# Both dense layers and the output product of the last supertile: pairwise semaphore counts, and one output path for every supertile

A Trainium2 kernel in raw Bass, reviewed for correctness before it was run.

## The reference

~~~python
import numpy as np
import jax
import jax.numpy as jnp
def _softmax(x, axis=-1):
    return jax.nn.softmax(x, axis=axis)
def _gelu(x):
    return jax.nn.gelu(x, approximate=True)
def _silu(x):
    return jax.nn.silu(x)
def _sigmoid(x):
    return jax.nn.sigmoid(x)
def _layernorm(x, axis=-1, eps=1e-05):
    m = jnp.mean(x, axis=axis, keepdims=True)
    v = jnp.var(x, axis=axis, keepdims=True)
    return (x - m) / jnp.sqrt(v + eps)
def _scatter_add(tgt, idx, src, axis=0):
    return tgt.at[idx].add(src)
def _segment_sum(src, seg, n):
    return jax.ops.segment_sum(src, seg, n)
kernel_name = 'mk_dlrm_tower_d1_rec_r8_695d39'
def setup_inputs(seed: int=0):
    np.random.seed(seed)
    _w = jnp.asarray
    def _rec_inputs():
        import jax
        import jax.numpy as jnp
        _tk = jax.random.key(seed)
        ids = jnp.stack([jax.random.randint(jax.random.fold_in(_tk, 200 + f), (2048,), 0, v, jnp.int32) for f, v in enumerate([1000, 1250, 1250, 1000, 12500, 125000, 1250, 12500, 1250, 1000, 1250, 12500, 1000, 12500, 12500, 12500, 1000, 12500, 12500, 1000, 1250, 1000, 1000, 1000, 1250, 1000])], axis=1)
        tbl_0 = 0.05 * jax.random.normal(jax.random.fold_in(_tk, 500 + 0), (1000, 128), jnp.float32)
        tbl_1 = 0.05 * jax.random.normal(jax.random.fold_in(_tk, 500 + 1), (1250, 128), jnp.float32)
        tbl_2 = 0.05 * jax.random.normal(jax.random.fold_in(_tk, 500 + 2), (1250, 128), jnp.float32)
        tbl_3 = 0.05 * jax.random.normal(jax.random.fold_in(_tk, 500 + 3), (1000, 128), jnp.float32)
        tbl_4 = 0.05 * jax.random.normal(jax.random.fold_in(_tk, 500 + 4), (12500, 128), jnp.float32)
        tbl_5 = 0.05 * jax.random.normal(jax.random.fold_in(_tk, 500 + 5), (125000, 128), jnp.float32)
        tbl_6 = 0.05 * jax.random.normal(jax.random.fold_in(_tk, 500 + 6), (1250, 128), jnp.float32)
        tbl_7 = 0.05 * jax.random.normal(jax.random.fold_in(_tk, 500 + 7), (12500, 128), jnp.float32)
        tbl_8 = 0.05 * jax.random.normal(jax.random.fold_in(_tk, 500 + 8), (1250, 128), jnp.float32)
        tbl_9 = 0.05 * jax.random.normal(jax.random.fold_in(_tk, 500 + 9), (1000, 128), jnp.float32)
        tbl_10 = 0.05 * jax.random.normal(jax.random.fold_in(_tk, 500 + 10), (1250, 128), jnp.float32)
        tbl_11 = 0.05 * jax.random.normal(jax.random.fold_in(_tk, 500 + 11), (12500, 128), jnp.float32)
        tbl_12 = 0.05 * jax.random.normal(jax.random.fold_in(_tk, 500 + 12), (1000, 128), jnp.float32)
        tbl_13 = 0.05 * jax.random.normal(jax.random.fold_in(_tk, 500 + 13), (12500, 128), jnp.float32)
        tbl_14 = 0.05 * jax.random.normal(jax.random.fold_in(_tk, 500 + 14), (12500, 128), jnp.float32)
        tbl_15 = 0.05 * jax.random.normal(jax.random.fold_in(_tk, 500 + 15), (12500, 128), jnp.float32)
        tbl_16 = 0.05 * jax.random.normal(jax.random.fold_in(_tk, 500 + 16), (1000, 128), jnp.float32)
        tbl_17 = 0.05 * jax.random.normal(jax.random.fold_in(_tk, 500 + 17), (12500, 128), jnp.float32)
        tbl_18 = 0.05 * jax.random.normal(jax.random.fold_in(_tk, 500 + 18), (12500, 128), jnp.float32)
        tbl_19 = 0.05 * jax.random.normal(jax.random.fold_in(_tk, 500 + 19), (1000, 128), jnp.float32)
        tbl_20 = 0.05 * jax.random.normal(jax.random.fold_in(_tk, 500 + 20), (1250, 128), jnp.float32)
        tbl_21 = 0.05 * jax.random.normal(jax.random.fold_in(_tk, 500 + 21), (1000, 128), jnp.float32)
        tbl_22 = 0.05 * jax.random.normal(jax.random.fold_in(_tk, 500 + 22), (1000, 128), jnp.float32)
        tbl_23 = 0.05 * jax.random.normal(jax.random.fold_in(_tk, 500 + 23), (1000, 128), jnp.float32)
        tbl_24 = 0.05 * jax.random.normal(jax.random.fold_in(_tk, 500 + 24), (1250, 128), jnp.float32)
        tbl_25 = 0.05 * jax.random.normal(jax.random.fold_in(_tk, 500 + 25), (1000, 128), jnp.float32)
        _rk = jax.random.fold_in(_tk, 7)
        r_dense_features = -0.000520686 + 1.00062 * jax.random.normal(jax.random.fold_in(_rk, 101), (2048, 128), jnp.float32)
        W_top1 = 0.0405887 * jax.random.normal(jax.random.fold_in(_tk, 801), (607, 512), jnp.float32)
        W_top2 = 0.0441942 * jax.random.normal(jax.random.fold_in(_tk, 802), (512, 256), jnp.float32)
        W_top3 = 0.0625 * jax.random.normal(jax.random.fold_in(_tk, 803), (256, 1), jnp.float32)
        b_top1 = jnp.zeros((512,), jnp.float32)
        b_top2 = jnp.zeros((256,), jnp.float32)
        return (r_dense_features, ids, tbl_0, tbl_1, tbl_2, tbl_3, tbl_4, tbl_5, tbl_6, tbl_7, tbl_8, tbl_9, tbl_10, tbl_11, tbl_12, tbl_13, tbl_14, tbl_15, tbl_16, tbl_17, tbl_18, tbl_19, tbl_20, tbl_21, tbl_22, tbl_23, tbl_24, tbl_25, W_top1, b_top1, W_top2, b_top2, W_top3)
    r_dense_features, ids, tbl_0, tbl_1, tbl_2, tbl_3, tbl_4, tbl_5, tbl_6, tbl_7, tbl_8, tbl_9, tbl_10, tbl_11, tbl_12, tbl_13, tbl_14, tbl_15, tbl_16, tbl_17, tbl_18, tbl_19, tbl_20, tbl_21, tbl_22, tbl_23, tbl_24, tbl_25, W_top1, b_top1, W_top2, b_top2, W_top3 = _rec_inputs()
    def _L0_rec_setup():
        import jax, jax.numpy as jnp
        import numpy as np
        F = 26
        B, D = (2048, 128)
        _IU0, _IU1 = np.triu_indices(F + 1, k=1)
        _IU0 = jnp.asarray(_IU0)
        _IU1 = jnp.asarray(_IU1)
        key = jax.random.key(seed)
        k1, k2 = jax.random.split(key)
        dense_features = jax.random.normal(k1, (B, D), dtype=jnp.float32)
        sparse_features = jax.random.normal(k2, (B, F, D), dtype=jnp.float32)
        return {'dense_features': dense_features, 'sparse_features': sparse_features}
    _L0_rec_all = _L0_rec_setup()
    _L0_rec_in = {k: v for k, v in _L0_rec_all.items() if k in ()}
    del _L0_rec_all
    return {'r_dense_features': r_dense_features, 'ids': ids, 'tbl_0': tbl_0, 'tbl_1': tbl_1, 'tbl_2': tbl_2, 'tbl_3': tbl_3, 'tbl_4': tbl_4, 'tbl_5': tbl_5, 'tbl_6': tbl_6, 'tbl_7': tbl_7, 'tbl_8': tbl_8, 'tbl_9': tbl_9, 'tbl_10': tbl_10, 'tbl_11': tbl_11, 'tbl_12': tbl_12, 'tbl_13': tbl_13, 'tbl_14': tbl_14, 'tbl_15': tbl_15, 'tbl_16': tbl_16, 'tbl_17': tbl_17, 'tbl_18': tbl_18, 'tbl_19': tbl_19, 'tbl_20': tbl_20, 'tbl_21': tbl_21, 'tbl_22': tbl_22, 'tbl_23': tbl_23, 'tbl_24': tbl_24, 'tbl_25': tbl_25, 'W_top1': W_top1, 'b_top1': b_top1, 'W_top2': W_top2, 'b_top2': b_top2, 'W_top3': W_top3}
def reference(r_dense_features, ids, tbl_0, tbl_1, tbl_2, tbl_3, tbl_4, tbl_5, tbl_6, tbl_7, tbl_8, tbl_9, tbl_10, tbl_11, tbl_12, tbl_13, tbl_14, tbl_15, tbl_16, tbl_17, tbl_18, tbl_19, tbl_20, tbl_21, tbl_22, tbl_23, tbl_24, tbl_25, W_top1, b_top1, W_top2, b_top2, W_top3):
    import jax
    import jax.numpy as jnp
    def _L0_rec_ref(dense_features, sparse_features):
        import jax, jax.numpy as jnp
        import numpy as np
        F = 26
        B, D = (2048, 128)
        _IU0, _IU1 = np.triu_indices(F + 1, k=1)
        _IU0 = jnp.asarray(_IU0)
        _IU1 = jnp.asarray(_IU1)
        combined = jnp.concatenate([dense_features[:, None, :], sparse_features], axis=1)
        interactions = jnp.einsum('bfd,bgd->bfg', combined, combined)
        interactions_flat = interactions[:, _IU0, _IU1]
        return jnp.concatenate([dense_features, interactions_flat], axis=1)
    e = jnp.stack([tbl_0[ids[:, 0]], tbl_1[ids[:, 1]], tbl_2[ids[:, 2]], tbl_3[ids[:, 3]], tbl_4[ids[:, 4]], tbl_5[ids[:, 5]], tbl_6[ids[:, 6]], tbl_7[ids[:, 7]], tbl_8[ids[:, 8]], tbl_9[ids[:, 9]], tbl_10[ids[:, 10]], tbl_11[ids[:, 11]], tbl_12[ids[:, 12]], tbl_13[ids[:, 13]], tbl_14[ids[:, 14]], tbl_15[ids[:, 15]], tbl_16[ids[:, 16]], tbl_17[ids[:, 17]], tbl_18[ids[:, 18]], tbl_19[ids[:, 19]], tbl_20[ids[:, 20]], tbl_21[ids[:, 21]], tbl_22[ids[:, 22]], tbl_23[ids[:, 23]], tbl_24[ids[:, 24]], tbl_25[ids[:, 25]]], axis=1)
    z = _L0_rec_ref(r_dense_features, e)
    z = z.reshape(z.shape[0], -1)
    h = jnp.concatenate([z, r_dense_features], axis=1)
    h = jnp.maximum(h @ W_top1 + b_top1, 0.0)
    h = jnp.maximum(h @ W_top2 + b_top2, 0.0)
    y = h @ W_top3
    return y
_drawn_inputs = setup_inputs
def setup_inputs(seed=0):
    import zlib
    import numpy as np
    out = dict(_drawn_inputs(seed))
    spreads = {'b_top1': (0.0, 0.1), 'b_top2': (0.0, 0.1)}
    factors = {}
    for name, (base, spread) in spreads.items():
        noise = np.random.default_rng([zlib.crc32(name.encode()), seed]).standard_normal(out[name].shape)
        drawn = base * np.exp(spread * noise) if base else spread * noise
        out[name] = jnp.asarray(drawn.astype(out[name].dtype))
    for name, factor in factors.items():
        out[name] = (out[name] * factor).astype(out[name].dtype)
    return out
~~~

## The kernel before

This version passed the check below.

~~~python
from contextlib import ExitStack
import concourse.bass as bass
from concourse import mybir
BATCH, FIELDS, DIM = 2048, 26, 128
HOT = [0, 3, 9, 12, 16, 19, 21]
COLD = [f for f in range(FIELDS) if f not in HOT]
HOT_SIZE = 1000
HOT_CHUNKS = 8
HOT_ROWS = HOT_SIZE // HOT_CHUNKS
HOT_BUFFERS = 4
ROWS = FIELDS + 1
PLACES = [0] + [f + 1 for f in COLD] + [f + 1 for f in HOT]
COLD_SLOTS = len(COLD)
PADDED = 32
PAIRS = ROWS * (ROWS - 1) // 2
PAIR_CHUNKS = 3
CHUNK = PAIRS // PAIR_CHUNKS
SUPER = 256
SUPERS = BATCH // SUPER
HALVES = SUPER // 128
QUADS = 4
SIDE = ROWS - 1
STATIONARY = (QUADS - 1) * PADDED + SIDE
GROUPS = SUPER // QUADS
GRAM_CHUNK = 8
GRAM_CHUNKS = GROUPS // GRAM_CHUNK
HALF_CHUNKS = GRAM_CHUNKS // HALVES
HIDDEN1, HIDDEN2 = 512, 256
N1, N2 = HIDDEN1 // 128, HIDDEN2 // 128
COLS_PER_BANK = 8
TURNS = (ROWS - 1 + COLS_PER_BANK - 1) // COLS_PER_BANK
HOT_BANKS = [list(range(k, min(k + 2, len(HOT)))) for k in range(0, len(HOT), 2)]
COLD_BANKS = [list(range(k, min(k + 4, COLD_SLOTS))) for k in range(0, COLD_SLOTS, 4)]
W2_SLOT = 11
N_HOT, N_COLD = len(HOT_BANKS), len(COLD_BANKS)
COLD_TURNS = HALVES * N_COLD
DVE_COLD = COLD_TURNS // 2
ACT_STORES = N_HOT + COLD_TURNS - DVE_COLD
X_BANKS = 2
COLD_PS = [3, 4, 2, 5, 6]
LAST_PS = [0, 1, 7, 3, 2]
LAST_L1_PS = [0, 6, 1, 7]
LATE_BANKS = {8: 1, 9: 2}
TURN_PS = [2, 3, 4, 5]
def gathers_of(bank):
    return len(COLD_BANKS[bank])
def columns_of(turn):
    return [c for c in range(turn * COLS_PER_BANK, (turn + 1) * COLS_PER_BANK) if c < ROWS - 1]
def pair_start(col):
    return col * (ROWS - 1) - col * (col - 1) // 2
def pair_order():
    order = []
    for p in range(ROWS):
        for q in range(p + 1, ROWS):
            low, high = sorted((PLACES[p], PLACES[q]))
            order.append(pair_start(low) + high - low - 1)
    return order
def build(nc, dense, ids, hot_ids, tables, w_dense, w_pairs, w_2, b1, b2, w_3, out):
    f32, f32r, i32 = mybir.dt.float32, mybir.dt.float32r, mybir.dt.int32
    ALU, ACT = mybir.AluOpType, mybir.ActivationFunctionType
    ctx = ExitStack()
    def sb(name, shape, dt=f32):
        return ctx.enter_context(nc.sbuf_tensor(name, shape, dt))
    def sem(name):
        return ctx.enter_context(nc.semaphore(name))
    with ctx:
        ident = sb("ident", [128, 128])
        row_number = sb("row_number", [128, HOT_CHUNKS])
        row_number_int = sb("row_number_int", [128, HOT_CHUNKS], i32)
        index = sb("index", [128, HALVES, COLD_SLOTS], i32)
        cold_rows = sb("cold_rows", [128, HALVES, COLD_SLOTS, DIM])
        dense_rows = sb("dense_rows", [DIM, SUPER])
        hot_index = sb("hot_index", [128, len(HOT), SUPER], i32)
        hot_hi = sb("hot_hi", [HOT_ROWS, len(HOT), HOT_CHUNKS, DIM], f32r)
        hot_lo = sb("hot_lo", [HOT_ROWS, len(HOT), HOT_CHUNKS, DIM], f32r)
        onehot = sb("onehot", [HOT_ROWS, HOT_BUFFERS, HOT_CHUNKS, SUPER], f32r)
        x = sb("x", [DIM, GROUPS, QUADS, PADDED])
        gram = sb("gram", [128, SIDE, GROUPS])
        dense_hi, dense_lo = sb("dense_hi", [DIM, SUPER], f32r), sb("dense_lo", [DIM, SUPER], f32r)
        pairs_hi = sb("pairs_hi", [CHUNK, PAIR_CHUNKS, SUPER], f32r)
        pairs_lo = sb("pairs_lo", [CHUNK, PAIR_CHUNKS, SUPER], f32r)
        hidden = sb("hidden", [128, (N1 + N2) * SUPER])
        h1_hi, h1_lo = sb("h1_hi", [128, N1, SUPER], f32r), sb("h1_lo", [128, N1, SUPER], f32r)
        wd_hi, wd_lo = sb("wd_hi", [DIM, HIDDEN1], f32r), sb("wd_lo", [DIM, HIDDEN1], f32r)
        wp_hi = sb("wp_hi", [CHUNK, PAIR_CHUNKS, HIDDEN1], f32r)
        wp_lo = sb("wp_lo", [CHUNK, PAIR_CHUNKS, HIDDEN1], f32r)
        w2_hi, w2_lo = sb("w2_hi", [128, N1, HIDDEN2], f32r), sb("w2_lo", [128, N1, HIDDEN2], f32r)
        w3_sb = sb("w3_sb", [128, N2])
        bias_1 = sb("bias_1", [128, N1])
        bias_2 = sb("bias_2", [128, N2])
        weighed = sb("weighed", [128, 2, SUPER])
        ones = sb("ones", [128, 1])
        y = sb("y", [128, BATCH // 128])
        table_size = HOT_CHUNKS * DIM
        staged = x[0:HOT_ROWS].rearrange("p j s r -> p (j s r)").rearrange("p (t n) -> p t n", n=table_size)
        wd_staged = hidden[:, 0:2 * HIDDEN1].rearrange("p (t n) -> p t n", t=2)
        wp_staged = hidden[0:CHUNK, 0:PAIR_CHUNKS * HIDDEN1].rearrange("p (c n) -> p c n", c=PAIR_CHUNKS)
        w2_staged = cold_rows[:, HALVES - 1, W2_SLOT:W2_SLOT + N1 * HIDDEN2 // DIM, :]
        w2_staged = w2_staged.rearrange("p r d -> p (r d)").rearrange("p (c n) -> p c n", c=N1)
        pairs = hidden[0:GROUPS, 0:QUADS * PAIRS].rearrange("j (s k) -> j s k", s=QUADS)
        h1 = hidden[:, 0:N1 * SUPER].rearrange("p (n b) -> p n b", n=N1)
        h2 = hidden[:, N1 * SUPER:(N1 + N2) * SUPER].rearrange("p (n b) -> p n b", n=N2)
        ps = ctx.enter_context(nc.psum_tensor("ps", [128, 8, 512], f32))
        ps_m = ps[:, 2:4, :]
        ps_gram = ps[:, 4:8, :].rearrange("p k (q n) -> p (k q) n", n=128)
        ids_loaded = [sem(f"ids_loaded_{h}") for h in range(HALVES)]
        dense_loaded = sem("dense_loaded")
        dense_placed = sem("dense_placed")
        hot_ids_loaded = sem("hot_ids_loaded")
        table_loaded = [sem(f"table_loaded_{t}") for t in range(len(HOT))]
        hi_ready, lo_ready = sem("hi_ready"), sem("lo_ready")
        gathered = [[sem(f"gathered_{h}_{b}") for b in range(N_COLD)] for h in range(HALVES)]
        small_weights_loaded = sem("small_weights_loaded")
        weights_staged = [sem(f"weights_staged_{k}") for k in range(3)]
        wd_summed = sem("wd_summed")
        weights_hi, weights_lo = sem("weights_hi"), sem("weights_lo")
        padding_cleared = sem("padding_cleared")
        cleared = sem("cleared")
        ident_ready = sem("ident_ready")
        numbered = sem("numbered")
        row_number_ready = sem("row_number_ready")
        onehot_ready = sem("onehot_ready")
        hot_read = sem("hot_read")
        cold_turned = sem("cold_turned")
        stored_act, stored_dve = sem("stored_act"), sem("stored_dve")
        dense_split = [sem("dense_split_act"), sem("dense_split_dve")]
        gram_ready = sem("gram_ready")
        gram_stored = sem("gram_stored")
        gram_stored_dve = sem("gram_stored_dve")
        cols_turned = sem("cols_turned")
        cols_stored = [sem("cols_stored_act"), sem("cols_stored_dve")]
        pairs_turned = sem("pairs_turned")
        pairs_split = [sem("pairs_split_act"), sem("pairs_split_dve")]
        l1_ready, l2_ready, l3_ready = sem("l1_ready"), sem("l2_ready"), sem("l3_ready")
        h1_stored = sem("h1_stored")
        h1_split = [sem("h1_split_act"), sem("h1_split_dve")]
        h2_stored = sem("h2_stored")
        weighed_ready = sem("weighed_ready")
        ones_ready = sem("ones_ready")
        y_stored = sem("y_stored")
        y_sent = sem("y_sent")
        def cold_stored(m):
            return m // 2 + 1, (m + 1) // 2
        block = ctx.enter_context(nc.Block())
        @block.sync
        def _(sp):
            def load_ids(h, i):
                sp.dma_start(index[:, h, :], ids[:, h, bass.ds(i, 1), :].rearrange("p o f -> p (o f)")
                             ).then_inc(ids_loaded[h], 16)
            def load_dense(i):
                sp.dma_start(dense_rows[:, :], dense[bass.ds(i, 1), :, :].rearrange("o d b -> (o d) b")
                             ).then_inc(dense_loaded, 16)
            def load_hot_ids(i):
                src = hot_ids[bass.ds(i, 1), :].rearrange("o n -> (o n)").partition_broadcast(128)
                sp.dma_start(hot_index[:, :, :].rearrange("p t b -> p (t b)"), src).then_inc(hot_ids_loaded, 16)
            load_ids(0, 0)
            for t in range(len(HOT)):
                sp.dma_start(staged[:, t, :], tables[HOT[t]].rearrange("(p c) d -> p (c d)", c=HOT_CHUNKS)
                             ).then_inc(table_loaded[t], 16)
                if t == 0:
                    load_hot_ids(0)
            load_ids(1, 0)
            load_dense(0)
            for dst, src in ((w3_sb[:, :], w_3), (bias_1[:, :], b1), (bias_2[:, :], b2)):
                sp.dma_start(dst, src).then_inc(small_weights_loaded, 16)
            sp.dma_start(w2_staged, w_2).then_inc(weights_staged[0], 16)
            sp.dma_start(wd_staged, w_dense).then_inc(weights_staged[1], 16)
            def load_next(i, first):
                for h in range(HALVES):
                    for b in range(N_COLD):
                        sp.wait_ge(gathered[h][b], (i + 1) * gathers_of(b) * 16)
                    sp.nop(nofuse=True)
                    load_ids(h, i + 1)
                    if h == 0:
                        sp.wait_ge(onehot_ready, (i + 1) * len(HOT))
                        sp.nop(nofuse=True)
                        load_hot_ids(i + 1)
                    if first and h == 0:
                        sp.wait_ge(weights_lo, 2)
                        sp.dma_start(wp_staged, w_pairs).then_inc(weights_staged[2], 16)
                    if h == 0:
                        sp.wait_ge(dense_placed, i + 1)
                        sp.wait_ge(dense_split[0], i + 1)
                        sp.wait_ge(dense_split[1], i + 1)
                        sp.nop(nofuse=True)
                        load_dense(i + 1)
            load_next(0, True)
            with sp.Fori(1, SUPERS - 1) as i:
                load_next(i, False)
            sp.wait_ge(y_stored, SUPERS + 1)
            sp.dma_start(out, y[:, :]).then_inc(y_sent, 16)
            sp.wait_ge(y_sent, 16)
        @block.gpsimd
        def _(pool):
            pool.memset(ident[:, :], 0.0).then_inc(cleared, 1)
            pool.iota(row_number_int[:, :], pattern=[[1, HOT_CHUNKS]], base=0,
                      channel_multiplier=HOT_CHUNKS).then_inc(numbered, 1)
            pool.wait_ge(cleared, 1)
            pool.affine_select(out=ident[:, :], in_=ident[:, :], compare_op=ALU.not_equal, fill=1.0,
                               base=0, pattern=[[-1, 128]], channel_multiplier=1).then_inc(ident_ready, 1)
            def gather(i, first):
                for h in range(HALVES):
                    pool.wait_ge(ids_loaded[h], (i + 1) * 16)
                    pool.nop(nofuse=True)
                    for b in range(N_COLD):
                        if not first:
                            pool.wait_ge(cold_turned, i * COLD_TURNS + (h * N_COLD + b + 1 - COLD_TURNS))
                            pool.nop(nofuse=True)
                        for slot in COLD_BANKS[b]:
                            if first and h == HALVES - 1 and slot == W2_SLOT:
                                pool.wait_ge(weights_lo, 1)
                                pool.nop(nofuse=True)
                            pool.indirect_dma_start(
                                cold_rows[:, h, slot, :], None, tables[COLD[slot]],
                                bass.IndirectOffsetOnAxis(ap=index[:, h, slot:slot + 1], axis=0),
                            ).then_inc(gathered[h][b], 16)
            gather(0, True)
            with pool.Fori(1, SUPERS) as i:
                gather(i, False)
        def cold_bank(m, last):
            return (LAST_PS if last and m >= N_COLD else COLD_PS)[m % N_COLD]
        def cold_store(m, last):
            h, b = divmod(m, N_COLD)
            slots = COLD_BANKS[b]
            src = ps[:, cold_bank(m, last), 0:len(slots) * 128].rearrange("d (r b) -> d r b", b=128)
            js = slice(h * GROUPS // HALVES, (h + 1) * GROUPS // HALVES)
            return x[:, js, :, 1 + slots[0]:2 + slots[-1]].rearrange("d j s r -> d r (j s)"), src
        def hot_store(a):
            n, first = len(HOT_BANKS[a]), 1 + COLD_SLOTS + HOT_BANKS[a][0]
            src = ps[:, a % X_BANKS, 0:n * SUPER].rearrange("d (r b) -> d r b", b=SUPER)
            return x[:, :, :, first:first + n].rearrange("d j s r -> d r (j s)"), src
        def gram_copy(c, s):
            at = (c % 2) * GRAM_CHUNK
            src = ps_gram[PADDED * s:PADDED * s + SIDE, at:at + GRAM_CHUNK, s * SIDE:(s + 1) * SIDE]
            dst = gram[PADDED * s:PADDED * s + SIDE, :, c * GRAM_CHUNK:(c + 1) * GRAM_CHUNK]
            return dst.rearrange("g f j -> g j f"), src
        def store_columns(engine, copy, i, t, odd):
            engine.wait_ge(cols_turned, i * TURNS + t + 1)
            for k, f in enumerate(columns_of(t)):
                if k % 2 == odd:
                    n = ROWS - 1 - f
                    at = odd * GROUPS
                    src = ps[at:at + GROUPS, TURN_PS[t], (k // 2) * 128:(k // 2 + 1) * 128]
                    src = src.rearrange("j (s g) -> j s g", s=QUADS)
                    done = copy(pairs[:, :, pair_start(f):pair_start(f) + n], src[:, :, f:SIDE])
            return done
        def l1_out(n, last):
            if last:
                return ps[:, LAST_L1_PS[n], 0:SUPER]
            return ps_m[:, n // 2, (n % 2) * SUPER:(n % 2 + 1) * SUPER]
        last_out = [ps[:, LAST_L1_PS[half], 0:1] for half in range(HALVES)]
        def turned_pairs(part, dst):
            chunks = [0, 1] if part == 0 else [2]
            src = ps_m[0:CHUNK, part, 0:len(chunks) * SUPER].rearrange("p (c s j) -> p c s j", c=len(chunks), s=QUADS)
            return dst[:, chunks[0]:chunks[-1] + 1, :].rearrange("p c (j s) -> p c s j", s=QUADS), src
        weights = ((w2_staged, w2_hi, w2_lo), (wd_staged[:, 0, :], wd_hi, wd_lo), (wp_staged, wp_hi, wp_lo))
        @block.scalar
        def _(act):
            def store_hot(i, a):
                act.wait_ge(hot_read, i * len(HOT) + min(2 * a + 2, len(HOT)))
                act.activation(*hot_store(a), ACT.Copy).then_inc(stored_act, 1)
            def place_dense(i):
                act.wait_ge(dense_loaded, (i + 1) * 16)
                act.activation(x[:, :, :, 0:1].rearrange("d j s r -> d (j s r)"), dense_rows[:, :],
                               ACT.Copy).then_inc(dense_placed, 1)
            def copy(dst, src):
                return act.activation(dst, src, ACT.Copy)
            def supertile(i, first, last):
                def hot(a):
                    if not last:
                        store_hot(i + 1, a)
                def store_cold(banks):
                    for m in banks:
                        if m % 2 == 0:
                            act.wait_ge(cold_turned, i * COLD_TURNS + m + 1)
                            act.activation(*cold_store(m, last), ACT.Copy).then_inc(stored_act, 1)
                store_cold(range(N_COLD))
                if first:
                    for a in range(HOT_BUFFERS // 2, N_HOT):
                        store_hot(0, a)
                    split_high(1)
                act.activation(dense_hi[:, :], dense_rows[:, :], ACT.Copy).then_inc(dense_split[0], 1)
                for h in range(HALVES):
                    if last and h == 0:
                        store_cold(m for m in range(N_COLD, COLD_TURNS) if m not in LATE_BANKS)
                    if not last and h == 1:
                        store_cold(range(N_COLD, COLD_TURNS))
                    for c in range(h * HALF_CHUNKS, (h + 1) * HALF_CHUNKS):
                        act.wait_ge(gram_ready, i * GRAM_CHUNKS + c + 1)
                        for s in range(QUADS // 2 if last else QUADS):
                            done = act.activation(*gram_copy(c, s), ACT.Copy)
                        done.then_inc(gram_stored, 1)
                        if last:
                            store_cold(m for m, after in LATE_BANKS.items() if after == c)
                    if first and h == 0:
                        split_high(2)
                if not last:
                    place_dense(i + 1)
                hot(0)
                if first:
                    act.wait_ge(weights_lo, len(weights))
                for t in range(TURNS):
                    store_columns(act, copy, i, t, 1).then_inc(cols_stored[0], 1)
                hot(1)
                for part in range(2):
                    act.wait_ge(pairs_turned, i * 2 + part + 1)
                    act.activation(*turned_pairs(part, pairs_hi), ACT.Copy).then_inc(pairs_split[0], 1)
                for n in range(N1):
                    if last:
                        act.wait_ge(l1_ready, i * N1 + n + 1)
                    elif n % 2 == 0:
                        act.wait_ge(l1_ready, i * N1 + n + 2)
                    act.activation(h1_hi[:, n, :], l1_out(n, last), ACT.Relu, bias=bias_1[:, n:n + 1]).then_inc(h1_split[0], 1)
                for m in range(N2):
                    act.wait_ge(l2_ready, i * 2 + m + 1)
                    act.activation(h2[:, m, :], ps_m[:, m, 0:SUPER], ACT.Relu,
                                   bias=bias_2[:, m:m + 1]).then_inc(h2_stored, 1)
                hot(2)
                act.wait_ge(l3_ready, i + 1)
                if last:
                    for half in range(HALVES):
                        done = act.activation(y[:, i * HALVES + half:i * HALVES + half + 1], last_out[half], ACT.Copy)
                    done.then_inc(y_stored, 1)
                else:
                    act.activation(y[:, bass.ds(i * HALVES, HALVES)], ps_m[:, 0, 0:HALVES],
                                   ACT.Copy).then_inc(y_stored, 1)
                hot(3)
            def split_high(k):
                staged_w, hi, _ = weights[k]
                if k == 1:
                    act.wait_ge(wd_summed, 1)
                else:
                    act.wait_ge(weights_staged[k], 16)
                act.activation(hi[:], staged_w, ACT.Copy).then_inc(weights_hi, 1)
            act.memzero(y[:, :]).then_inc(y_stored, 1)
            for t in range(len(HOT)):
                act.wait_ge(table_loaded[t], 16)
                act.activation(hot_hi[:, t].rearrange("p c d -> p (c d)"), staged[:, t, :],
                               ACT.Copy).then_inc(hi_ready, 1)
            split_high(0)
            act.wait_ge(lo_ready, len(HOT))
            act.memzero(x[:, :, :, ROWS:PADDED]).then_inc(padding_cleared, 1)
            for a in range(HOT_BUFFERS // 2):
                store_hot(0, a)
            place_dense(0)
            act.wait_ge(small_weights_loaded, 3 * 16)
            supertile(0, True, False)
            with act.Fori(1, SUPERS - 1) as i:
                supertile(i, False, False)
            supertile(SUPERS - 1, False, True)
        @block.vector
        def _(dve):
            def split_low(t):
                dve.wait_ge(hi_ready, t + 1)
                dve.tensor_tensor(hot_lo[:, t].rearrange("p c d -> p (c d)"), staged[:, t, :],
                                  hot_hi[:, t].rearrange("p c d -> p (c d)").bitcast(f32),
                                  ALU.subtract).then_inc(lo_ready, 1)
            def split_low_weights(k):
                staged_w, hi, lo = weights[k]
                dve.wait_ge(weights_hi, k + 1)
                dve.tensor_tensor(lo[:], staged_w, hi[:].bitcast(f32), ALU.subtract).then_inc(weights_lo, 1)
            def make_onehot(i, t, first):
                if t >= HOT_BUFFERS:
                    dve.wait_ge(hot_read, i * len(HOT) + t - HOT_BUFFERS + 1)
                elif not first:
                    last_user = max(u for u in range(len(HOT)) if u % HOT_BUFFERS == t)
                    dve.wait_ge(hot_read, (i - 1) * len(HOT) + last_user + 1)
                for c in range(HOT_CHUNKS):
                    done = dve.tensor_scalar(onehot[:, t % HOT_BUFFERS, c, :], hot_index[0:HOT_ROWS, t, :],
                                             row_number[0:HOT_ROWS, c:c + 1], None, ALU.is_equal)
                done.then_inc(onehot_ready, 1)
            def supertile(i, first, last):
                def onehots(*ts):
                    if not last:
                        for t in ts:
                            make_onehot(i + 1, t, False)
                def next_ids():
                    if not last:
                        dve.wait_ge(hot_ids_loaded, (i + 2) * 16)
                def store_cold(banks):
                    for m in banks:
                        if m % 2:
                            dve.wait_ge(cold_turned, i * COLD_TURNS + m + 1)
                            dve.tensor_copy(*cold_store(m, last)).then_inc(stored_dve, 1)
                def split_dense():
                    dve.wait_ge(dense_split[0], i + 1)
                    dve.tensor_tensor(dense_lo[:, :], dense_rows[:, :], dense_hi[:, :].bitcast(f32),
                                      ALU.subtract).then_inc(dense_split[1], 1)
                if not first:
                    next_ids()
                    onehots(0)
                for h in range(HALVES):
                    store_cold(m for m in range(h * N_COLD, (h + 1) * N_COLD) if not (last and m in LATE_BANKS))
                    if first and h == 0:
                        for t in range(HOT_BUFFERS, len(HOT)):
                            make_onehot(0, t, True)
                        dve.wait_ge(weights_staged[1], 16)
                        dve.tensor_tensor(wd_staged[:, 0, :], wd_staged[:, 0, :], wd_staged[:, 1, :],
                                          ALU.add).then_inc(wd_summed, 1)
                        split_low_weights(0)
                        split_low_weights(1)
                        split_dense()
                        next_ids()
                        onehots(0, 1, 2)
                    elif h == 0:
                        split_dense()
                        onehots(1, 2, 3)
                if first:
                    split_low_weights(2)
                    onehots(3)
                onehots(4, 5)
                if last:
                    for c in range(GRAM_CHUNKS):
                        dve.wait_ge(gram_ready, i * GRAM_CHUNKS + c + 1)
                        for s in range(QUADS // 2, QUADS):
                            done = dve.tensor_copy(*gram_copy(c, s))
                        done.then_inc(gram_stored_dve, 1)
                        store_cold(m for m, after in LATE_BANKS.items() if after == c)
                if first:
                    dve.wait_ge(weights_lo, len(weights))
                for t in range(TURNS):
                    store_columns(dve, dve.tensor_copy, i, t, 0).then_inc(cols_stored[1], 1)
                for part in range(2):
                    dve.wait_ge(pairs_split[0], i * 2 + part + 1)
                    chunks = slice(0, 2) if part == 0 else slice(2, 3)
                    for c in range(PAIR_CHUNKS)[chunks]:
                        at = (c % 2) * SUPER
                        src = ps_m[0:CHUNK, part, at:at + SUPER].rearrange("p (s j) -> p s j", s=QUADS)
                        hi, lo = (v[:, c, :].rearrange("p (j s) -> p s j", s=QUADS) for v in (pairs_hi, pairs_lo))
                        done = dve.tensor_tensor(lo, src, hi.bitcast(f32), ALU.subtract)
                    done.then_inc(pairs_split[1], 1)
                onehots(*range(6, len(HOT)))
                def split_h1(blocks):
                    dve.tensor_tensor(h1_lo[:, blocks, :], h1[:, blocks, :], h1_hi[:, blocks, :].bitcast(f32),
                                      ALU.subtract).then_inc(h1_split[1], 1)
                for n in range(N1):
                    if last:
                        dve.wait_ge(h1_split[0], i * N1 + n + 1)
                    elif n % 2 == 0:
                        dve.wait_ge(h1_split[0], i * N1 + n + 2)
                    dve.tensor_scalar(h1[:, n, :], l1_out(n, last), bias_1[:, n:n + 1], 0.0,
                                      ALU.add, ALU.max).then_inc(h1_stored, 1)
                    if last:
                        dve.wait_ge(h1_stored, i * N1 + n + 1)
                        split_h1(slice(n, n + 1))
                    elif n % 2:
                        dve.wait_ge(h1_stored, i * N1 + n + 1)
                        split_h1(slice(n - 1, n + 1))
                dve.wait_ge(h2_stored, i * N2 + 1)
                dve.tensor_scalar(weighed[:, 0, :], h2[:, 0, :], w3_sb[:, 0:1], None,
                                  ALU.mult).then_inc(weighed_ready, 1)
                if not last:
                    dve.wait_ge(h2_stored, (i + 1) * N2)
                    dve.wait_ge(weighed_ready, i * N2 + 1)
                    dve.scalar_tensor_tensor(weighed[:, 1, :], h2[:, 1, :], w3_sb[:, 1:2], weighed[:, 0, :],
                                             ALU.mult, ALU.add).then_inc(weighed_ready, 1)
            dve.memset(ones[:, :], 1.0).then_inc(ones_ready, 1)
            dve.memset(gram[:, :, :], 0.0).then_inc(padding_cleared, 1)
            dve.wait_ge(numbered, 1)
            dve.tensor_copy(row_number[:, :], row_number_int[:, :]).then_inc(row_number_ready, 1)
            dve.wait_ge(row_number_ready, 1)
            for t in range(len(HOT)):
                split_low(t)
                if t == 0:
                    dve.wait_ge(hot_ids_loaded, 16)
                if t < HOT_BUFFERS:
                    make_onehot(0, t, True)
            dve.wait_ge(lo_ready, len(HOT))
            dve.wait_ge(small_weights_loaded, 3 * 16)
            supertile(0, True, False)
            with dve.Fori(1, SUPERS - 1) as i:
                supertile(i, False, False)
            supertile(SUPERS - 1, False, True)
        @block.tensor
        def _(pe):
            def read_hot(i, t, first):
                if t % 2 == 0:
                    if t // 2 >= X_BANKS:
                        pe.wait_ge(stored_act, i * ACT_STORES + t // 2 - X_BANKS + 1)
                    elif not first:
                        last_user = max(a for a in range(N_HOT) if a % X_BANKS == t // 2)
                        pe.wait_ge(stored_act, (i - 1) * ACT_STORES + last_user + 1)
                if first:
                    pe.wait_ge(lo_ready, t + 1)
                pe.wait_ge(onehot_ready, i * len(HOT) + t + 1)
                o = ps[:, (t // 2) % X_BANKS, (t % 2) * SUPER:(t % 2 + 1) * SUPER]
                for c in range(HOT_CHUNKS):
                    for part in (hot_hi, hot_lo):
                        done = pe.matmul(o, part[:, t, c, :], onehot[:, t % HOT_BUFFERS, c, :],
                                         start=c == 0 and part is hot_hi,
                                         stop=c == HOT_CHUNKS - 1 and part is hot_lo)
                done.then_inc(hot_read, 1)
            def high_products(o, terms, start):
                for k, (w_hi, w_lo, z, _) in enumerate(terms):
                    pe.matmul(o, w_hi, z, start=start and k == 0, stop=False)
                    pe.matmul(o, w_lo, z, start=False, stop=False)
            def low_products(o, terms, stop=True):
                for k, (w_hi, _, _, z_lo) in enumerate(terms):
                    done = pe.matmul(o, w_hi, z_lo, start=False, stop=stop and k == len(terms) - 1)
                return done
            def dense_term(n):
                w = slice(n * 128, (n + 1) * 128)
                return [(wd_hi[:, w], wd_lo[:, w], dense_hi[:, :], dense_lo[:, :])]
            def pair_terms(n):
                w = slice(n * 128, (n + 1) * 128)
                return [(wp_hi[:, c, w], wp_lo[:, c, w], pairs_hi[:, c, :], pairs_lo[:, c, :])
                        for c in range(PAIR_CHUNKS)]
            def early_dense_products(n):
                high_products(l1_out(n, True), dense_term(n), True)
                low_products(l1_out(n, True), dense_term(n), False)
            def supertile(i, first, last):
                def hot(*ts):
                    if not last:
                        for t in ts:
                            read_hot(i + 1, t, False)
                def cold_in_x(m):
                    act_count, dve_count = cold_stored(m)
                    pe.wait_ge(stored_act, i * ACT_STORES + N_HOT + act_count)
                    pe.wait_ge(stored_dve, i * DVE_COLD + dve_count)
                def turn_cold(banks):
                    for m in banks:
                        h, b = divmod(m, N_COLD)
                        bank = cold_bank(m, last)
                        if h == 0 and bank == 2:
                            pe.wait_ge(y_stored, i + 1)
                        if h == 1 and not last and bank in (4, 6):
                            pe.wait_ge(gram_stored, i * GRAM_CHUNKS + HALF_CHUNKS - (bank == 4))
                        if h == 1 and last and b == 0:
                            pe.wait_ge(stored_act, i * ACT_STORES + N_HOT)
                        if h == 1 and last and bank == 3:
                            cold_in_x(N_COLD - 1)
                        pe.wait_ge(gathered[h][b], (i + 1) * gathers_of(b) * 16)
                        for k, slot in enumerate(COLD_BANKS[b]):
                            done = pe.transpose(ps[:, bank, k * 128:(k + 1) * 128], cold_rows[:, h, slot, :],
                                                ident[:, :])
                        done.then_inc(cold_turned, 1)
                turn_cold(range(N_COLD))
                if first:
                    for t in range(HOT_BUFFERS, len(HOT)):
                        read_hot(0, t, True)
                for h in range(HALVES):
                    if last and h == 0:
                        turn_cold(m for m in range(N_COLD, COLD_TURNS) if m not in LATE_BANKS)
                    if not last and h == 1:
                        turn_cold(range(N_COLD, COLD_TURNS))
                    if not (first and h == 0):
                        hot(h)
                    if first:
                        pe.wait_ge(padding_cleared, 2)
                    pe.wait_ge(dense_placed, i + 1)
                    cold_in_x((h + 1) * N_COLD - 1)
                    for c in range(h * HALF_CHUNKS, (h + 1) * HALF_CHUNKS):
                        if last and c == 1:
                            cold_in_x(min(LATE_BANKS) - 1)
                        if c % HALF_CHUNKS >= 2 or (last and h == 1):
                            pe.wait_ge(gram_stored, i * GRAM_CHUNKS + c - 1)
                            if last:
                                pe.wait_ge(gram_stored_dve, c - 1)
                        for q in range(GRAM_CHUNK):
                            j = c * GRAM_CHUNK + q
                            done = pe.matmul(ps_gram[0:STATIONARY, (c % 2) * GRAM_CHUNK + q, 0:QUADS * SIDE],
                                             x[:, j, :, :].rearrange("d s r -> d (s r)")[:, 1:1 + STATIONARY],
                                             x[:, j, :, 0:SIDE], start=True, stop=True)
                        done.then_inc(gram_ready, 1)
                        if last:
                            turn_cold(m for m, after in LATE_BANKS.items() if after == c)
                    if first and h == 0:
                        hot(0)
                hot(2)
                if last:
                    pe.wait_ge(dense_split[1], i + 1)
                    for n in (0, 2):
                        early_dense_products(n)
                pe.wait_ge(gram_stored, (i + 1) * GRAM_CHUNKS)
                if last:
                    pe.wait_ge(gram_stored_dve, GRAM_CHUNKS)
                pe.nop(nofuse=True)
                for t in range(TURNS):
                    for k, f in enumerate(columns_of(t)[::2]):
                        done = pe.transpose(ps[:, TURN_PS[t], k * 128:(k + 1) * 128],
                                            gram[:, f:f + 2, :].rearrange("q f j -> q (f j)"), ident[:, :])
                    done.then_inc(cols_turned, 1)
                hot(3)
                if last:
                    for n in (1, 3):
                        early_dense_products(n)
                pe.wait_ge(cols_stored[0], (i + 1) * TURNS)
                pe.wait_ge(cols_stored[1], (i + 1) * TURNS)
                pe.nop(nofuse=True)
                for c in range(PAIR_CHUNKS):
                    for s in range(QUADS):
                        at = (c % 2) * SUPER + s * GROUPS
                        done = pe.transpose(ps_m[0:CHUNK, c // 2, at:at + GROUPS],
                                            pairs[:, s, c * CHUNK:(c + 1) * CHUNK], ident[0:GROUPS, 0:GROUPS])
                    if c >= 1:
                        done.then_inc(pairs_turned, 1)
                hot(4)
                if first:
                    pe.wait_ge(weights_lo, len(weights))
                if not last:
                    pe.wait_ge(dense_split[1], i + 1)
                    pe.wait_ge(pairs_split[0], (i + 1) * 2)
                    pe.wait_ge(pairs_split[1], (i + 1) * 2)
                for n in range(N1):
                    o = l1_out(n, last)
                    if not last:
                        high_products(o, dense_term(n) + pair_terms(n), True)
                        done = low_products(o, dense_term(n) + pair_terms(n))
                    else:
                        if n == 0:
                            pe.wait_ge(pairs_split[0], i * 2 + 1)
                        high_products(o, pair_terms(n)[:2], False)
                        if n == 0:
                            pe.wait_ge(pairs_split[0], (i + 1) * 2)
                        high_products(o, pair_terms(n)[2:], False)
                        if n == 0:
                            pe.wait_ge(pairs_split[1], (i + 1) * 2)
                        done = low_products(o, pair_terms(n))
                    done.then_inc(l1_ready, 1)
                hot(5)
                terms = [[(w2_hi[:, n, m * 128:(m + 1) * 128], w2_lo[:, n, m * 128:(m + 1) * 128],
                           h1_hi[:, n, :], h1_lo[:, n, :]) for n in range(N1)] for m in range(N2)]
                pe.wait_ge(h1_split[0], i * N1 + 2)
                if not last:
                    pe.wait_ge(h1_stored, i * N1 + 2)
                high_products(ps_m[:, 0, 0:SUPER], terms[0][:2], True)
                pe.wait_ge(h1_split[0], (i + 1) * N1)
                high_products(ps_m[:, 0, 0:SUPER], terms[0][2:], False)
                if not last:
                    pe.wait_ge(h1_stored, (i + 1) * N1)
                high_products(ps_m[:, 1, 0:SUPER], terms[1], True)
                pe.wait_ge(h1_split[1], i * 2 + (N1 if last else 2))
                for m in range(N2):
                    low_products(ps_m[:, m, 0:SUPER], terms[m]).then_inc(l2_ready, 1)
                hot(*range(6, len(HOT)))
                if last:
                    pe.wait_ge(weighed_ready, i * N2 + 1)
                    for half in range(HALVES):
                        samples = slice(half * 128, (half + 1) * 128)
                        pe.matmul(last_out[half], weighed[:, 0, samples], ones[:, :], start=True, stop=False)
                    pe.wait_ge(h2_stored, (i + 1) * N2)
                    for half in range(HALVES):
                        samples = slice(half * 128, (half + 1) * 128)
                        done = pe.matmul(last_out[half], h2[:, 1, samples], w3_sb[:, 1:2], start=False, stop=True)
                else:
                    pe.wait_ge(h2_stored, (i + 1) * N2)
                    pe.wait_ge(weighed_ready, (i + 1) * N2)
                    for half in range(HALVES):
                        done = pe.matmul(ps_m[:, 0, half:half + 1], weighed[:, 1, half * 128:(half + 1) * 128],
                                         ones[:, :], start=True, stop=True)
                done.then_inc(l3_ready, 1)
            for t in range(HOT_BUFFERS):
                read_hot(0, t, True)
            pe.wait_ge(ident_ready, 1)
            pe.wait_ge(ones_ready, 1)
            supertile(0, True, False)
            with pe.Fori(1, SUPERS - 1) as i:
                supertile(i, False, False)
            supertile(SUPERS - 1, False, True)
def kernel(**inputs):
    import numpy as np
    import concourse.bacc as bacc
    from concourse.bass_utils import run_bass_kernel_spmd
    nc = bacc.Bacc("TRN2", target_bir_lowering=False, num_devices=1)
    arrays = {}
    def given(name, array):
        a = np.ascontiguousarray(array)
        arrays[name] = a
        return nc.dram_tensor(name, a.shape, mybir.dt.from_np(a.dtype), kind="ExternalInput").ap()
    def on_partitions(array, p):
        a = np.asarray(array)
        return a.reshape(-1, p, a.shape[-1]).transpose(1, 0, 2)
    all_ids = np.asarray(inputs["ids"])
    dense = given("dense_dram", np.asarray(inputs["r_dense_features"]).reshape(SUPERS, SUPER, DIM).transpose(0, 2, 1))
    ids = given("ids_dram", all_ids[:, COLD].reshape(SUPERS, HALVES, 128, len(COLD)).transpose(2, 1, 0, 3))
    hot_ids = given("hot_ids_dram", all_ids[:, HOT].reshape(SUPERS, SUPER, len(HOT))
                    .transpose(0, 2, 1).reshape(SUPERS, -1))
    tables = [given(f"tbl_{f}_dram", inputs[f"tbl_{f}"]) for f in range(FIELDS)]
    w1 = np.asarray(inputs["W_top1"])
    w_dense = given("w_dense_dram", on_partitions(np.concatenate([w1[:DIM], w1[DIM + PAIRS:]]), DIM))
    w_pairs = given("w_pairs_dram", on_partitions(w1[DIM:DIM + PAIRS][pair_order()], CHUNK))
    w_2 = given("w_2_dram", on_partitions(inputs["W_top2"], 128))
    w_3 = given("w_3_dram", np.asarray(inputs["W_top3"]).reshape(N2, 128).T)
    b1 = given("b1_dram", np.asarray(inputs["b_top1"]).reshape(N1, 128).T)
    b2 = given("b2_dram", np.asarray(inputs["b_top2"]).reshape(N2, 128).T)
    out = nc.dram_tensor("y_dram", (128, BATCH // 128), mybir.dt.float32, kind="ExternalOutput").ap()
    build(nc, dense, ids, hot_ids, tables, w_dense, w_pairs, w_2, b1, b2, w_3, out)
    result = run_bass_kernel_spmd(nc, [arrays], core_ids=[0])
    return result.results[0]["y_dram"].T.reshape(BATCH, 1)
~~~

## The change

The last supertile had its own finer handshakes in layer 1 and its own two-step output product in separate PSUM banks. This version gives every supertile the same scheme. `l1_ready`, `h1_stored` and `h1_split[1]` now advance once per pair of hidden blocks. The output product always multiplies `weighed[:, 1, ...]` by `ones` into `ps_m[:, 0, 0:HALVES]`. The last supertile keeps its own layer-1 banks and its early dense products.

~~~diff
--- before.py
+++ after.py
@@ -37,12 +37,12 @@
 DVE_COLD = COLD_TURNS // 2
 ACT_STORES = N_HOT + COLD_TURNS - DVE_COLD
 X_BANKS = 2
 COLD_PS = [3, 4, 2, 5, 6]
+TURN_PS = [2, 3, 4, 5]
 LAST_PS = [0, 1, 7, 3, 2]
+LATE_BANKS = {8: 1, 9: 2}
 LAST_L1_PS = [0, 6, 1, 7]
-LATE_BANKS = {8: 1, 9: 2}
-TURN_PS = [2, 3, 4, 5]
 def gathers_of(bank):
     return len(COLD_BANKS[bank])
 def columns_of(turn):
     return [c for c in range(turn * COLS_PER_BANK, (turn + 1) * COLS_PER_BANK) if c < ROWS - 1]
@@ -247,9 +247,8 @@
         def l1_out(n, last):
             if last:
                 return ps[:, LAST_L1_PS[n], 0:SUPER]
             return ps_m[:, n // 2, (n % 2) * SUPER:(n % 2 + 1) * SUPER]
-        last_out = [ps[:, LAST_L1_PS[half], 0:1] for half in range(HALVES)]
         def turned_pairs(part, dst):
             chunks = [0, 1] if part == 0 else [2]
             src = ps_m[0:CHUNK, part, 0:len(chunks) * SUPER].rearrange("p (c s j) -> p c s j", c=len(chunks), s=QUADS)
             return dst[:, chunks[0]:chunks[-1] + 1, :].rearrange("p c (j s) -> p c s j", s=QUADS), src
@@ -305,26 +304,20 @@
                 for part in range(2):
                     act.wait_ge(pairs_turned, i * 2 + part + 1)
                     act.activation(*turned_pairs(part, pairs_hi), ACT.Copy).then_inc(pairs_split[0], 1)
                 for n in range(N1):
-                    if last:
-                        act.wait_ge(l1_ready, i * N1 + n + 1)
-                    elif n % 2 == 0:
-                        act.wait_ge(l1_ready, i * N1 + n + 2)
-                    act.activation(h1_hi[:, n, :], l1_out(n, last), ACT.Relu, bias=bias_1[:, n:n + 1]).then_inc(h1_split[0], 1)
+                    if n % 2 == 0:
+                        act.wait_ge(l1_ready, i * 2 + n // 2 + 1)
+                    act.activation(h1_hi[:, n, :], l1_out(n, last), ACT.Relu,
+                                   bias=bias_1[:, n:n + 1]).then_inc(h1_split[0], 1)
                 for m in range(N2):
                     act.wait_ge(l2_ready, i * 2 + m + 1)
                     act.activation(h2[:, m, :], ps_m[:, m, 0:SUPER], ACT.Relu,
                                    bias=bias_2[:, m:m + 1]).then_inc(h2_stored, 1)
                 hot(2)
                 act.wait_ge(l3_ready, i + 1)
-                if last:
-                    for half in range(HALVES):
-                        done = act.activation(y[:, i * HALVES + half:i * HALVES + half + 1], last_out[half], ACT.Copy)
-                    done.then_inc(y_stored, 1)
-                else:
-                    act.activation(y[:, bass.ds(i * HALVES, HALVES)], ps_m[:, 0, 0:HALVES],
-                                   ACT.Copy).then_inc(y_stored, 1)
+                act.activation(y[:, bass.ds(i * HALVES, HALVES)], ps_m[:, 0, 0:HALVES],
+                               ACT.Copy).then_inc(y_stored, 1)
                 hot(3)
             def split_high(k):
                 staged_w, hi, _ = weights[k]
                 if k == 1:
@@ -429,32 +422,27 @@
                         hi, lo = (v[:, c, :].rearrange("p (j s) -> p s j", s=QUADS) for v in (pairs_hi, pairs_lo))
                         done = dve.tensor_tensor(lo, src, hi.bitcast(f32), ALU.subtract)
                     done.then_inc(pairs_split[1], 1)
                 onehots(*range(6, len(HOT)))
-                def split_h1(blocks):
-                    dve.tensor_tensor(h1_lo[:, blocks, :], h1[:, blocks, :], h1_hi[:, blocks, :].bitcast(f32),
-                                      ALU.subtract).then_inc(h1_split[1], 1)
                 for n in range(N1):
                     if last:
                         dve.wait_ge(h1_split[0], i * N1 + n + 1)
                     elif n % 2 == 0:
                         dve.wait_ge(h1_split[0], i * N1 + n + 2)
-                    dve.tensor_scalar(h1[:, n, :], l1_out(n, last), bias_1[:, n:n + 1], 0.0,
-                                      ALU.add, ALU.max).then_inc(h1_stored, 1)
-                    if last:
-                        dve.wait_ge(h1_stored, i * N1 + n + 1)
-                        split_h1(slice(n, n + 1))
-                    elif n % 2:
-                        dve.wait_ge(h1_stored, i * N1 + n + 1)
-                        split_h1(slice(n - 1, n + 1))
+                    done = dve.tensor_scalar(h1[:, n, :], l1_out(n, last), bias_1[:, n:n + 1], 0.0, ALU.add, ALU.max)
+                    if n % 2:
+                        done.then_inc(h1_stored, 1)
+                        dve.wait_ge(h1_stored, i * 2 + n // 2 + 1)
+                        dve.tensor_tensor(h1_lo[:, n - 1:n + 1, :], h1[:, n - 1:n + 1, :],
+                                          h1_hi[:, n - 1:n + 1, :].bitcast(f32),
+                                          ALU.subtract).then_inc(h1_split[1], 1)
                 dve.wait_ge(h2_stored, i * N2 + 1)
                 dve.tensor_scalar(weighed[:, 0, :], h2[:, 0, :], w3_sb[:, 0:1], None,
                                   ALU.mult).then_inc(weighed_ready, 1)
-                if not last:
-                    dve.wait_ge(h2_stored, (i + 1) * N2)
-                    dve.wait_ge(weighed_ready, i * N2 + 1)
-                    dve.scalar_tensor_tensor(weighed[:, 1, :], h2[:, 1, :], w3_sb[:, 1:2], weighed[:, 0, :],
-                                             ALU.mult, ALU.add).then_inc(weighed_ready, 1)
+                dve.wait_ge(h2_stored, (i + 1) * N2)
+                dve.wait_ge(weighed_ready, i * N2 + 1)
+                dve.scalar_tensor_tensor(weighed[:, 1, :], h2[:, 1, :], w3_sb[:, 1:2], weighed[:, 0, :],
+                                         ALU.mult, ALU.add).then_inc(weighed_ready, 1)
             dve.memset(ones[:, :], 1.0).then_inc(ones_ready, 1)
             dve.memset(gram[:, :, :], 0.0).then_inc(padding_cleared, 1)
             dve.wait_ge(numbered, 1)
             dve.tensor_copy(row_number[:, :], row_number_int[:, :]).then_inc(row_number_ready, 1)
@@ -615,40 +603,31 @@
                         high_products(o, pair_terms(n)[2:], False)
                         if n == 0:
                             pe.wait_ge(pairs_split[1], (i + 1) * 2)
                         done = low_products(o, pair_terms(n))
-                    done.then_inc(l1_ready, 1)
+                    if n % 2:
+                        done.then_inc(l1_ready, 1)
                 hot(5)
                 terms = [[(w2_hi[:, n, m * 128:(m + 1) * 128], w2_lo[:, n, m * 128:(m + 1) * 128],
                            h1_hi[:, n, :], h1_lo[:, n, :]) for n in range(N1)] for m in range(N2)]
                 pe.wait_ge(h1_split[0], i * N1 + 2)
                 if not last:
-                    pe.wait_ge(h1_stored, i * N1 + 2)
+                    pe.wait_ge(h1_stored, i * 2 + 1)
                 high_products(ps_m[:, 0, 0:SUPER], terms[0][:2], True)
                 pe.wait_ge(h1_split[0], (i + 1) * N1)
                 high_products(ps_m[:, 0, 0:SUPER], terms[0][2:], False)
                 if not last:
-                    pe.wait_ge(h1_stored, (i + 1) * N1)
+                    pe.wait_ge(h1_stored, (i + 1) * 2)
                 high_products(ps_m[:, 1, 0:SUPER], terms[1], True)
-                pe.wait_ge(h1_split[1], i * 2 + (N1 if last else 2))
+                pe.wait_ge(h1_split[1], (i + 1) * 2)
                 for m in range(N2):
                     low_products(ps_m[:, m, 0:SUPER], terms[m]).then_inc(l2_ready, 1)
                 hot(*range(6, len(HOT)))
-                if last:
-                    pe.wait_ge(weighed_ready, i * N2 + 1)
-                    for half in range(HALVES):
-                        samples = slice(half * 128, (half + 1) * 128)
-                        pe.matmul(last_out[half], weighed[:, 0, samples], ones[:, :], start=True, stop=False)
-                    pe.wait_ge(h2_stored, (i + 1) * N2)
-                    for half in range(HALVES):
-                        samples = slice(half * 128, (half + 1) * 128)
-                        done = pe.matmul(last_out[half], h2[:, 1, samples], w3_sb[:, 1:2], start=False, stop=True)
-                else:
-                    pe.wait_ge(h2_stored, (i + 1) * N2)
-                    pe.wait_ge(weighed_ready, (i + 1) * N2)
-                    for half in range(HALVES):
-                        done = pe.matmul(ps_m[:, 0, half:half + 1], weighed[:, 1, half * 128:(half + 1) * 128],
-                                         ones[:, :], start=True, stop=True)
+                pe.wait_ge(h2_stored, (i + 1) * N2)
+                pe.wait_ge(weighed_ready, (i + 1) * N2)
+                for half in range(HALVES):
+                    done = pe.matmul(ps_m[:, 0, half:half + 1], weighed[:, 1, half * 128:(half + 1) * 128],
+                                     ones[:, :], start=True, stop=True)
                 done.then_inc(l3_ready, 1)
             for t in range(HOT_BUFFERS):
                 read_hot(0, t, True)
             pe.wait_ge(ident_ready, 1)
~~~

## The check

The check is the build for the chip, then a run in the instruction-level simulator with its race detector on. The run must end, and the outputs must be finite and agree with the reference within bounds. The ways it can end:

A. it passes
B. a data race: two accesses to the same memory (SBUF, PSUM or DRAM) that nothing orders, a PSUM bank conflict among them
C. a semaphore race: a wait that different increments can meet, or an increment or clear that is not ordered with a wait and can change what the wait sees
D. deadlock or hang: instructions wait on each other for ever, whether the build finds the cycle, the simulator stops, or the run times out
E. NaN or inf turns up in an output or on the way
F. wrong values: finite, but they differ from the reference by more than the check allows
G. a read of memory that was never written or still holds another tile's data, or an access out of bounds
H. the build refuses the kernel: no space, an operand or instruction that the hardware rules do not allow, or a check of the builder such as low-precision accumulation
I. the chip stops the program with an error

## The review, before the run

N1 = 4, N2 = 2, HALVES = 2, SUPERS = 8; the last supertile has i = 7.

**l1_ready.** PE increments under `if n % 2`, so twice per supertile and 16 times in all. ACT waits on even n for `i * 2 + n // 2 + 1`, which is 2i+1 and 2i+2. At i = 7 these are 15 and 16, and both are reached. The increment on n = 1 must also cover the matmuls of n = 0. PE completes matmuls in order, and `gram_ready` already relies on this with one increment for eight matmuls. No other engine waits on `l1_ready`.

**h1_split[0].** ACT still increments once per n, four per supertile. The DVE waits (`i * N1 + n + 1` when last, else `i * N1 + n + 2`) and the PE waits (`i * N1 + 2`, `(i + 1) * N1`) are unchanged and match.

**h1_stored.** It is now incremented on odd n only, two per supertile. DVE waits for 2i+1 and 2i+2. PE, when not last, waits for `i * 2 + 1` before overwriting bank 2 and `(i + 1) * 2` before bank 3. All old uses of `N1` with this semaphore were converted.

**Same-engine read after write on h1.** This place deserves the least trust. The subtract reads `h1[:, n - 1:n + 1, :]`, but only block n's `tensor_scalar` increments. Under "VectorE: DVE Perf Modes", the Trainium skill says program order alone does not make such a read safe. Here a wait on the later write stands between, and VectorE completes in order, so block n-1 has landed too. `make_onehot` relies on the same property: eight `tensor_scalar` instructions, one increment, and PE reads all eight results. Closed.

**h1_split[1].** Two increments per supertile, now in the last one as well. PE waits for `(i + 1) * 2`, 16 at i = 7. A leftover `N1` here would have hung; it is gone.

**weighed_ready and h2_stored.** DVE now runs both weighing steps in every supertile, so the count is 16 at the end and `(i + 1) * N2` is met. The second step waits for `weighed_ready` at `i * N2 + 1`, its own first step. Rewriting `weighed[:, 1]` is ordered after the earlier PE read through `l2_ready` and `h2_stored`. The chain PE, ACT, DVE, PE, ACT has no cycle.

**PSUM in the last supertile.** Layer 1 uses banks 0, 6, 1, 7, and nothing writes them after layer 1 now that `last_out` is gone. Layer 2 uses banks 2 and 3; their turned pairs were read before `pairs_split[0]` and `pairs_split[1]` reached `(i + 1) * 2`, on which PE waits at n = 0. Skipping `h1_stored` when last is therefore still right. The output product overwrites bank 2 after `h2_stored` has reached `(i + 1) * N2`, so ACT has finished reading both layer-2 banks. DVE reads each layer-1 bank only after ACT's read of it, while PE is on a different bank.

**Accumulation flags.** The two output matmuls share bank 2, each with `start=True, stop=True`, in different columns. The second start clears bits, not data ("PSUM — Partial Sum Buffer" in the Trainium skill), and neither column accumulates further.

**Aliasing in hidden.** `h1` overlays `pairs`, but h1 writes follow `l1_ready`, hence the pair transposes. Before the next `pairs` writes, PE has waited on `h1_split[1]` and `weighed_ready`.

**y.** `bass.ds(i * HALVES, HALVES)` with a plain integer already occurs at i = 0. At i = 7 it gives columns 14 and 15. `y_stored` reaches 1 + 8 = 9, the count that sync waits for.

**Names and numerics.** No use of `last_out` or `split_h1` remains, and the reordered constants do not depend on one another. The last output is the same fp32 sum as in the other supertiles.

Chances: A 95%, B 2%, C 1%, D 1%, E 0%, F 0.5%, G 0%, H 0.5%, I 0%.

Forecast: A

## The result

The version passed the check.

## Which parts matter

Each of these was run through the same check:

- the change without its part at lines 251 to 313 (from `last_out = [ps[:, LAST_L1_PS[half], 0:1] for half in range(HALVES)]`) of the kernel before: deadlocked ("DeadlockException: Deadlock detected! / simulate(): machine quiescent with 51 timeline(s) still parked — deadlock: /   core 0 I-1013: parked on SemWait { wait: SyncWait { sync_type: semaphore, id: 156, ant_name: Some("h1_split_act"), wait_mode: sem_ge_imm, wait_value: Some(4), wait_reg: None }, receive_overhead_ns: 7 }")

## Why

The change replaces a per-block count with a per-pair count on three semaphores (on `h1_split[1]` only in the last supertile) and must convert every wait with it. N1 = 4, N2 = 2 and SUPERS = 8.

**`l1_ready`: the place a run decides.** PE increments under `if n % 2:`, twice per supertile. ACT waits for `i * 2 + n // 2 + 1`, that is 1 and 2 at i = 0, and 15 and 16 at i = 7. The increment on odd n also covers the even block before it, because PE finishes its matmuls in issue order.

The run without lines 251 to 313 kept ACT's old waits, `i * N1 + n + 2`, with PE's new increments. At i = 0 ACT asks for 2 before block 0 and for 4 before block 2. In PE's code the two layer-1 increments of supertile 0 come first, then `pe.wait_ge(h1_split[0], (i + 1) * N1)`, which is 4, and only in the next supertile a third increment.

ACT has raised `h1_split[0]` to 2 and stands before block 2. PE stands at its wait for 4, so it never gives the increments ACT needs, and ACT never gives the two that PE needs.

The tool shows a wait on `h1_split_act` for value 4. That value occurs only at i = 0, on PE as above and on DVE as `i * N1 + n + 2` with n = 2. The message does not say which engine owns I-1013.

**`h1_stored`.** DVE increments on odd n only, and waits for `i * 2 + n // 2 + 1`. PE, when not last, waits for `i * 2 + 1` before bank 2 and `(i + 1) * 2` before bank 3. A leftover `(i + 1) * N1` would ask for 4 at i = 0 when 2 arrive, and hang (not run). The wait before the subtract follows the later of the two `tensor_scalar` writes, so, with DVE's instructions finishing in order, both halves of `h1[:, n - 1:n + 1, :]` are written.

**`h1_split[1]`.** Each supertile adds two, and PE waits for `(i + 1) * 2`, 16 at the end. The old `N1 if last` would ask for 14 + 4 = 18 and hang (not run).

**`weighed_ready`.** DVE now runs both steps in the last supertile, so 16 is reached. Keeping `if not last:` around the second step would stop the count at 15 and hang PE (not run).

**Bank 2 in the last supertile.** The output product writes `ps_m[:, 0, half:half + 1]`. `pe.wait_ge(h2_stored, (i + 1) * N2)` puts that after ACT's reads of both layer-2 banks. Each half is one matmul with `start=True, stop=True`, so the second start loses no partial sum. The old form kept two groups open, one per half, and gave them separate banks; that need is gone.

**`y`.** PE writes bank 2, so ACT must read `ps_m[:, 0, 0:HALVES]` as well. Had ACT kept reading `last_out`, it would have taken column 0 of banks 0 and 6, which still hold layer-1 sums: finite wrong outputs. The run with the part left out stopped in supertile 0, so it shows nothing about it.

The evidence does not isolate the `h1_stored`, `h1_split[1]`, `weighed_ready` or output-product changes; those rest on the counts and the pass. Nothing shows the effect on run time.

## On a chip

The subtract waits on the second of two `tensor_scalar` writes only, so on a chip it rests on VectorE finishing its instructions in order; the Trainium skill ("PSUM — Partial Sum Buffer") calls that engine's queue strict FIFO. The bank ordering in the last supertile rests on the code's waits. No chip run is shown.

## The review in hindsight

The review was right. The step that decided it was to count increments per supertile for each of the changed semaphores and match every waiter: "PE increments under `if n % 2`, so twice per supertile" against ACT's 15 and 16. The run with ACT's old waits shows that these waits have to change together with PE's increments.

It gave the `l1_ready` waits as 2i+1 and 2i+2 and put in numbers only for i = 7. ACT's old waits already hang at i = 0, where the wait for 4 meets a count of 2, and the deadlock's value of 4 belongs to that first supertile. The conclusion does not change.

The place it trusted least, the read of `h1` after two writes with one increment, was closed by DVE's in-order completion and by the existing use in `make_onehot`. The clean pass agrees with that but does not test it separately.

## What to carry to other kernels

When a semaphore's increments are thinned from one per block to one per pair, list every wait on it across all engines and recompute each threshold for the first and the last trip. A single waiter left on the old scale can park several engines, as the run with ACT's old `l1_ready` waits did. The wait shown in the message may be on a different semaphore from the mismatched one: there it was `h1_split_act`, while the mismatch was on `l1_ready`.
